# A change to a kernel

A Trainium2 kernel in raw Bass. Each change is traced through the code before it is run; then its result is given, and at the end why.

## The kernel

This version passes the check below. Parts that the changes do not touch are left out, as marked.

~~~python
from contextlib import ExitStack
import concourse.bass as bass
from concourse import mybir
P = 128
F32 = mybir.dt.float32
I32 = mybir.dt.int32
BF16 = mybir.dt.bfloat16
ALU = mybir.AluOpType
ACT = mybir.ActivationFunctionType
AX = mybir.AxisListType
ds = bass.ds
CHUNKS_PER_GROUP = 7
LAG = 5
EPS = 1e-5
def gnn_moe(nc, x, src_t, dst_t, dst_first, wgt_t, w_nbr, w_own, bias, Wr, br, ln_g, ln_b, W1, b1, W2, b2, out):
    D = x.shape[1]
    NT = x.shape[0] // P
    N = 3125
    NROW = NT * P
    NCH = src_t.shape[1]
    CG = CHUNKS_PER_GROUP
    NG = NCH // CG
    NIT = NG // 2
    E = b1.shape[0]
# ... lines 25 to 30 stand in the diff
    TRASH = NROW
    assert NCH == 2 * NIT * CG and NT == TG * NTG and KD == 2 and MT % 4 == 0
    assert LAG + 2 < NIT < NT + LAG
    ctx = ExitStack()
    with ctx:
        def sb(name, cols, dt=F32, parts=P):
            return ctx.enter_context(nc.sbuf_tensor(name, [parts, cols], dt))
        def bank(name, n=1):
            return ctx.enter_context(nc.psum_tensor(name, [P, n, 512], F32))
        def sem(name):
# ... lines 41 to 48 stand in the diff
        def early(cols):
            cut[0] += cols
            assert cut[0] <= E * KH * D
            return w2_sb[:, cut[0] - cols:cut[0]]
        agg_t = early(KD * AW)
# ... lines 54 to 77 stand in the diff
        eps_sb = sb("eps_sb", 1)
        bias_sb = sb("bias_sb", D)
        br_sb = sb("br_sb", E)
        wr_sb = sb("wr_sb", KD * E)
        lng_sb, lnb_sb = sb("lng_sb", KD * E), sb("lnb_sb", KD * E)
        stat = sb("stat", 2 * TG * 6)
        mv = sb("mv", NT * 2)
# ... lines 85 to 93 stand in the diff
        slot_i = sb("slot_i", 2 * NT, I32)
        part_i = sb("part_i", 4 * NT, I32)
# ... lines 96 to 121 stand in the diff
        least_ready = sem("least_ready")
        edge_tables, bad_summed, bad_ready = sem("edge_tables"), sem("bad_summed"), sem("bad_ready")
        gathered = [sem(f"gathered{k}") for k in range(2 * CG)]
        staged = [sem(f"staged{k}") for k in range(2)]
        s_ready, group_done, group_added = sem("s_ready"), sem("group_done"), sem("group_added")
        r_gathered = [sem(f"r_gathered{k}") for k in range(CG)]
        r_staged, r_s, r_done, r_added, r_shift = (
            sem("r_staged"), sem("r_s"), sem("r_done"), sem("r_added"), sem("r_shift"))
# ... lines 130 to 133 left out
        z_ready, stat2, var2, std2, rstd2, zn_scale, zn_ready, zn_out = (
            sem("z_ready"), sem("stat2"), sem("var2"), sem("std2"), sem("rstd2"), sem("zn_scale"), sem("zn_ready"),
            sem("zn_out"))
        z_tr, z_copied, logit_done, logit_added = (
            sem("z_tr"), sem("z_copied"), sem("logit_done"), sem("logit_added"))
        carried, pool_carried = sem("carried"), sem("pool_carried")
# ... lines 140 to 151 stand in the diff
        @block.sync
        def _(sp):
            for g in range(NTG):
# ... lines 155 to 158 left out
            sp.dma_start(wown_sb.rearrange("p (k n) -> p k n", k=KD),
                         w_own.rearrange("(k p) n -> p k n", p=P)).then_inc(small_in, 16)
            sp.dma_start(bias_sb[:, :], bias.rearrange("(a n) -> a n", a=1).to_broadcast([P, D])
                         ).then_inc(small_in, 16)
            sp.dma_start(br_sb[:, :], br.rearrange("(a n) -> a n", a=1).to_broadcast([P, E])
                         ).then_inc(small_in, 16)
# ... lines 165 to 193 stand in the diff
                        sp.wait_ge(group_done, 2 * i + half + 1)
                        stage(2 * i + 2 + half, half)
                if tile:
# ... lines 197 to 210 stand in the diff
            n = 0
            for t, v in ((ident, 0.0), (lower, 1.0), (ones, 1.0), (eps_sb, EPS)):
                pool.memset(t[:, :], v).then_inc(pool_step, 1)
# ... lines 214 to 226 left out
            pool.iota(node_id[:, :], [[P, NT]], base=1, channel_multiplier=1,
                      allow_small_or_imprecise_dtypes=True).then_inc(consts_ready, 1)
            pool.iota(trash_id[:, :], [[1, 1]], base=TRASH + 1, channel_multiplier=1,
                      allow_small_or_imprecise_dtypes=True).then_inc(consts_ready, 1)
            pool.iota(early_g[:, NG:2 * NG], [[P, NIT], [0, 2]], base=(1 - LAG) * P, channel_multiplier=0,
                      allow_small_or_imprecise_dtypes=True).then_inc(least_ready, 1)
            def gather(to, at, done):
                pool.indirect_dma_start(out=to, out_offset=None, in_=xn_dram,
                                        in_offset=bass.IndirectOffsetOnAxis(ap=at, axis=0)).then_inc(done, 16)
            pool.wait_ge(xn_out, 16 * NTG)
            pool.wait_ge(bad_ready, 1)
            bad = pool.value_load(bad_i[0:1, 0:1], min_val=0, max_val=1)
            with pool.If(bad):
                with pool.Fori(0, NT) as w:
                    with pool.Fori(0, NG) as g:
                        pool.wait_ge(r_done, w * NG + g + 1)
                        pool.dma_start(r_stage[:, :], src_t[:, ds(g * CG, CG)]).then_inc(r_staged, 16)
# ... lines 244 to 261 left out
            def rows(a, k):
                if not (isinstance(a, int) and a < 4):
                    pool.wait_ge(m_tr, a - 3)
                pool.tensor_copy(gat_stage[:, k:k + 1], slot_idx[:, ds(a, 1)]).then_inc(m_staged, 1)
                pool.wait_ge(m_staged, a + 1)
                pool.sem_inc(pool_carried, 1)
                pool.indirect_dma_start(
# ... lines 269 to 275 stand in the diff
                if not (isinstance(a, int) and a == 0):
                    pool.wait_ge(m_sum, 16 * a)
# ... lines 278 to 297 stand in the diff
            def step(ins):
# ... lines 299 to 316 stand in the diff
            step(dve.tensor_reduce(n_bad[:, 1:2], early_g[:, 0:NG], AX.X, ALU.add))
            step(dve.tensor_tensor(n_bad[:, 0:1], n_bad[:, 0:1], n_bad[:, 1:2], ALU.add))
            dve.tensor_scalar(n_bad[:, 2:3], n_bad[:, 0:1], -1.0, float(NCH + NG), ALU.mult, ALU.add
                              ).then_inc(edge_tables, 1)
            dve.wait_ge(bad_summed, 1)
# ... lines 322 to 353 stand in the diff
                    s = half * CG + k
                    last = dve.tensor_scalar(S[:, s * P:(s + 1) * P], iota_f[:, :], table[:, ds(c0 + k, 1)],
                                             wgt_sb[:, ds(c0 + k, 1)], ALU.is_equal, ALU.mult)
                last.then_inc(done, 1)
# ... lines 358 to 361 left out
            with dve.If(bad):
                dve.sem_inc(r_added, 1)
                dve.sem_inc(r_shift, 1)
                with dve.Fori(0, NT) as w:
                    with dve.Fori(0, NG) as g:
                        dve.wait_ge(r_done, w * NG + g + 1)
                        dve.wait_ge(r_shift, w + 1)
                        one_hots(rest, g * CG, 0, r_s)
# ... lines 370 to 384 stand in the diff
                dve.wait_ge(nbr_done, t + 1)
                dve.tensor_tensor(at, at, ps_o[:, 0, 0:D], ALU.add).then_inc(half_sum, 1)
                dve.wait_ge(half_sum, t + 1)
                dve.tensor_tensor(at, at, bias_sb[:, :], ALU.add).then_inc(x1_ready, 1)
# ... lines 389 to 394 left out
            def z_of(t):
                dve.wait_ge(std1, t + 1)
                dve.reciprocal(rs2[:, 0:1], rs2[:, 0:1]).then_inc(rstd1, 1)
                dve.wait_ge(rstd1, t + 1)
# ... lines 399 to 409 stand in the diff
            def zn_scale_of(t):
                dve.wait_ge(std2, t + 1)
                dve.reciprocal(rs2[:, 1:2], rs2[:, 1:2]).then_inc(rstd2, 1)
# ... lines 413 to 419 left out
            def iteration(i, chunks, norm, tile):
                if norm:
                    own_norm_of(i - LAG)
                if tile:
                    x1_of(i - LAG - 1)
                if chunks:
                    if not (isinstance(i, int) and i == 0):
                        dve.wait_ge(group_done, 2 * i - 1)
                    one_hots(rel, i * (2 * CG), 0, s_ready)
                if tile:
                    z_of(i - LAG - 1)
                if chunks:
                    if not (isinstance(i, int) and i == 0):
                        dve.wait_ge(group_done, 2 * i)
                    one_hots(rel, i * (2 * CG) + CG, 1, s_ready)
                if tile:
                    zn_scale_of(i - LAG - 1)
                if chunks:
                    for half in range(2):
                        g = 2 * i + half
                        base = dve.value_load(first_sb[0:1, ds(g, 1)], min_val=0, max_val=NROW)
                        dve.wait_ge(group_done, g + 1)
                        if not (isinstance(g, int) and g == 0):
                            dve.wait_ge(group_added, g)
                        sums(base, half, group_added)
                if tile:
                    logits_of(i - LAG - 1)
# ... lines 447 to 494 left out
            cnt, start, tiles, upto, tbase, off = per_e
# ... lines 496 to 510 left out
            for k, mask in enumerate((m1, m2)):
# ... lines 512 to 514 left out
                at = slot_i[:, k * NT:(k + 1) * NT]
                dve.tensor_scalar(part_i[:, 2 * k * NT:(2 * k + 1) * NT], at, 7, None, ALU.arith_shift_right)
                step(dve.tensor_scalar(part_i[:, (2 * k + 1) * NT:(2 * k + 2) * NT], at, P - 1, None, ALU.bitwise_and))
            step(dve.tensor_copy(place[:, :], part_i[:, :]))
            step(dve.tensor_scalar(tile_e[:, :], iota_f[:, 0:MT], tbase[:, 1:2], None, ALU.is_ge))
# ... lines 520 to 547 stand in the diff
                    if n == 0 and not (isinstance(a, int) and a == 0):
# ... lines 549 to 584 stand in the diff
                act.wait_ge(group_added, 2 * t + 2 * LAG)
                act.activation(tile_t[:, 0:KD * P].rearrange("p (k n) -> p k n", k=KD),
                               agg_v[:, :, ds(t * P, P)], ACT.Copy).then_inc(agg_copied, 1)
                act.wait_ge(own_tr, t + 1)
                act.activation(tile_t[:, KD * P:2 * KD * P], ps_t[:, 0, 0:KD * P], ACT.Copy).then_inc(own_copied, 1)
            def iteration(i, norm, tile):
                t = i - LAG - 1
                if tile:
                    act.wait_ge(var1, t + 1)
                    act.activation(rs2[:, 0:1], mv2[:, 1:2], ACT.Sqrt, bias=eps_sb[:, :]).then_inc(std1, 1)
                if norm:
                    copies(i - LAG)
                if tile:
                    act.wait_ge(var2, t + 1)
                    act.activation(rs2[:, 1:2], mv2[:, 3:4], ACT.Sqrt, bias=eps_sb[:, :]).then_inc(std2, 1)
# ... lines 600 to 611 stand in the diff
                iteration(i, True, True)
            def last_copies(t):
# ... lines 614 to 626 left out
            def scaled(a, k):
                e = act.value_load(tile_ei[0:1, ds(a, 1)], min_val=0, max_val=E - 1)
                act.wait_ge(m_tr, a + 1)
                if not (isinstance(a, int) and a < 2):
                    act.wait_ge(m_h, 2 * a - 2)
                for d in range(KD):
                    last = act.activation(xe_t[:, (k * KD + d) * P:(k * KD + d + 1) * P],
                                          ps_t[:, 0, d * P:(d + 1) * P], ACT.Identity,
                                          bias=lnb_sb[:, ds(e + d * E, 1)], scale=lng_sb[:, ds(e + d * E, 1)])
# ... lines 636 to 654 stand in the diff
            pe.wait_ge(consts_ready, 7)
            pe.matmul(ps_l[:, 0, 0:1], ones[:, :], n_bad[:, 2:3], start=True, stop=True).then_inc(bad_summed, 1)
            pe.wait_ge(small_in, 7 * 16)
            def products(half, rows_in, count, ready, count_s, free, count_f, done):
                for k in range(CG):
# ... lines 660 to 665 left out
                    for d in range(KD):
                        last = pe.matmul(ps_agg[:, 2 * half + d, 0:P], G[:, s * D + d * P:s * D + (d + 1) * P],
# ... lines 668 to 678 left out
            def group(i, half):
                first = isinstance(i, int) and i == 0
                products(half, gathered, 16 * i + 16, s_ready, 2 * i + half + 1,
                         group_added, None if first else 2 * i + half - 1, group_done)
            def own_transpose(t):
# ... lines 684 to 686 left out
                for d in range(KD):
                    last = pe.transpose(ps_t[:, 0, d * P:(d + 1) * P], one_tile[:, d * P:(d + 1) * P], ident[:, :])
                last.then_inc(own_tr, 1)
            def node_product(t):
# ... lines 691 to 694 left out
                for j, w in ((0, wnbr_sb), (1, wown_sb)):
                    for d in range(KD):
                        last = pe.matmul(ps_o[:, 0, 0:D], tile_t[:, (j * KD + d) * P:(j * KD + d + 1) * P],
                                         w[:, d * D:(d + 1) * D], start=(j + d == 0), stop=(j + d == KD))
                last.then_inc(nbr_done, 1)
            def z_transpose(t):
# ... lines 701 to 703 left out
                for d in range(KD):
                    last = pe.transpose(ps_l[:, 0, d * P:(d + 1) * P], zt[:, d * P:(d + 1) * P], ident[:, :])
                last.then_inc(z_tr, 1)
            def logits_of(t):
# ... lines 708 to 710 left out
                for d in range(KD):
                    last = pe.matmul(ps_l[:, 1, 0:E], z_t[:, d * P:(d + 1) * P], wr_sb[:, d * E:(d + 1) * E],
                                     start=(d == 0), stop=(d == KD - 1))
                last.then_inc(logit_done, 1)
            def iteration(i, chunks, norm, tile):
                if norm:
                    own_transpose(i - LAG)
                if chunks:
                    group(i, 0)
                if norm:
                    node_product(i - LAG)
                if tile:
                    z_transpose(i - LAG - 1)
                if chunks:
                    group(i, 1)
                if tile:
                    logits_of(i - LAG - 1)
# ... lines 728 to 734 left out
            with pe.Fori(NIT, NT + LAG) as i:
                iteration(i, False, True, True)
            iteration(NT + LAG, False, False, True)
# ... lines 738 to 761 stand in the diff
                    pe.wait_ge(m_xt, a)
                for d in range(KD):
                    last = pe.transpose(ps_t[:, 0, d * P:(d + 1) * P], xe[:, k * D + d * P:k * D + (d + 1) * P],
                                        ident[:, :])
                last.then_inc(m_tr, 1)
            def layer1(a, k, e):
# ... lines 768 to 789 stand in the diff
                    pe.wait_ge(m_gelu, 2 * a + n + 1)
                    if not (isinstance(a, int) and a == 0):
                        pe.wait_ge(m_htc, 2 * a - 1 + n)
                    for j in range(4):
                        last = pe.transpose(ps_ht[:, n, j * P:(j + 1) * P],
# ... lines 795 to 797 left out
            def tile(a, k, rows_ahead):
                if rows_ahead is not None:
                    rows_t(a + 1, (k + 1) % 4, rows_ahead)
                layer1(a, k % 2, expert(a))
                if not (isinstance(a, int) and a == 0):
                    layer2(a - 1, expert(a - 1))
# ... lines 804 to 815 stand in the diff
    import concourse.bacc as bacc
    from concourse.bass_utils import run_bass_kernel_spmd
    n, d = x.shape
    rows = -(-n // P) * P
    per_it = 2 * CHUNKS_PER_GROUP * P
    edges = -(-len(src) // per_it) * per_it
    experts, _, hidden = L0_ffn_W1.shape
# ... lines 823 to 825 left out
    arrays = {
# ... lines 827 to 832 left out
        "Wr": np.ascontiguousarray(np.asarray(L0_ffn_Wr).reshape(-1, P, experts).transpose(1, 0, 2).reshape(P, -1)),
        "br": np.asarray(L0_ffn_br),
# ... lines 835 to 844 stand in the diff
    args = [nc.dram_tensor(k, v.shape, mybir.dt.from_np(v.dtype), kind="ExternalInput").ap()
            for k, v in arrays.items()]
# ... lines 847 to 850 left out
~~~

## The check

Each version is built for the chip and then run in the instruction-level simulator with its race detector on. The run must end, and the outputs must be finite and agree with the reference within bounds. A version can fail by a data race, a semaphore race, a deadlock, NaN or inf, wrong values, a read of memory that it has not written, or a refusal by the build. The simulator fills memory that was never written with NaN and refuses most reads of bytes that still belong to an earlier tile. The race detector takes semaphore waits and drains, with what follows from them, as order. Queue order serves between TensorE's matmuls and transposes, except in the row-tile case below; on another engine it does not order a compute instruction's write after an earlier compute instruction's read, whatever the distance. It also counts as data races, when nothing orders them, two engines on one PSUM bank and 32-partition quadrant, reads included; two matmuls from different row tiles of one tiling mode into one bank and quadrant; and two Pool instructions in which different Q7 cores both read or both write the same 16 partitions, the cores being counted from each operand's start partition. A wait on an engine's compute instruction covers its earlier compute instructions. Most reads of SBUF or PSUM bytes last written under another tensor's name are refused, padding included.

## Change 1, to the kernel above

~~~diff
--- before.py
+++ after.py
@@ -25,6 +25,7 @@
     H = b1.shape[1]
     KD, KH = D // P, H // P
     MT = (2 * N + E * (P - 1)) // P
+    SURE = 2 * N // P // 4 * 4
     TG = 5
     NTG = NT // TG
     AW = NROW + P
@@ -41,8 +42,6 @@
             return ctx.enter_context(nc.semaphore(name))
         xn_dram = nc.dram_tensor("xn_dram", [NROW, D], F32).ap()
         ex_dram = nc.dram_tensor("ex_dram", [NROW + P, D], F32).ap()
-        b1s_dram = nc.dram_tensor("b1s_dram", [3, E * H], BF16).ap()
-        b2s_dram = nc.dram_tensor("b2s_dram", [3, E * D], BF16).ap()
         w1_sb = sb("w1_sb", E * KD * H)
         w2_sb = sb("w2_sb", E * KH * D)
         cut = [0]
@@ -54,24 +53,31 @@
         agg_v = agg_t.rearrange("p (k n) -> p k n", k=KD)
         xs = early(NT * D)
         wnbr_sb, wown_sb = early(KD * D), early(KD * D)
-        xg_stage = early(TG * D)
-        b1s_sb = sb("b1s_sb", E * H, BF16, 3)
-        b2s_sb = sb("b2s_sb", E * D, BF16, 3)
+        b2_sb = sb("b2_sb", E * D)
+        b1_sb = sb("b1_sb", E * H)
+        cut_b = [0]
+        def early_b(cols):
+            cut_b[0] += cols
+            assert cut_b[0] <= E * H
+            return b1_sb[:, cut_b[0] - cols:cut_b[0]]
+        S = early_b(2 * CG * P)
+        wgt_sb = early_b(NCH)
+        rel = early_b(NCH)
+        rest = early_b(NCH)
+        inside = early_b(NCH)
+        one_tile = early_b(D)
+        tile_t = early_b(2 * KD * P)
+        zt, zn, z_t = early_b(D), early_b(D), early_b(KD * P)
+        xg_stage = [early_b(TG * D), early(TG * D)]
         G = sb("G", 2 * CG * D)
-        S = sb("S", 2 * CG * P)
         dst_sb = sb("dst_sb", NCH, I32)
         first_sb = sb("first_sb", NG, I32)
-        wgt_sb = sb("wgt_sb", NCH)
-        rel = sb("rel", NCH)
-        rest = sb("rest", NCH)
-        inside = sb("inside", NCH)
         early_g = sb("early_g", 2 * NG)
         idx_stage, r_stage = sb("idx_stage", 2 * CG, I32), sb("r_stage", CG, I32)
         n_bad = sb("n_bad", 3)
         good = sb("good", 1)
         bad_i = sb("bad_i", 1, I32)
         ident, iota_f, ones, lower = sb("ident", P), sb("iota_f", P), sb("ones", P), sb("lower", P)
-        ones3 = sb("ones3", P, BF16, 3)
         iota_e, iota_e8 = sb("iota_e", NT * E), sb("iota_e8", NT * E)
         node_id = sb("node_id", NT)
         trash_id = sb("trash_id", 1)
@@ -85,9 +91,6 @@
         rstd = sb("rstd", NT)
         mv2, rs2 = sb("mv2", 4), sb("rs2", 2)
         nmr = sb("nmr", 1)
-        one_tile = sb("one_tile", D)
-        tile_t = sb("tile_t", 2 * KD * P)
-        zt, zn, z_t = sb("zt", D), sb("zn", D), sb("z_t", KD * P)
         logit = sb("logit", NT * E)
         small = [sb(f"small{i}", NT * E) for i in range(7)]
         per = [sb(f"per{i}", NT) for i in range(10)]
@@ -96,26 +99,23 @@
         place = sb("place", 4 * NT)
         per_e = [sb(f"per_e{i}", E) for i in range(6)]
         cnt_i = sb("cnt_i", 2 * E, I32)
-        hot_row, hot_tile = sb("hot_row", 2 * P), sb("hot_tile", 2 * 2 * MT)
+        hot_row, hot_tile = G[:, 0:2 * TG * P], G[:, 2 * TG * P:2 * TG * P + 4 * TG * MT]
         tok = sb("tok", 2 * MT)
         slot_idx = sb("slot_idx", MT, I32)
         tile_e, tile_ei = sb("tile_e", MT), sb("tile_ei", MT, I32)
+        tile_used, last_tile = sb("tile_used", MT, I32), sb("last_tile", 1, I32)
         gat_stage, sca_stage = sb("gat_stage", 4, I32), sb("sca_stage", 2, I32)
         hid, hid_t, xe, xe_t = G[:, 0:H], G[:, H:2 * H], G[:, 2 * H:2 * H + 4 * D], G[:, 2 * H + 4 * D:2 * H + 6 * D]
-        y = sb("y", 2 * D)
-        bpart = sb("bpart", 2 * (E * H // P))
-        bsplit = sb("bsplit", 3 * (E * H // P), BF16)
-        b2part = sb("b2part", 2 * (E * D // P))
-        b2split = sb("b2split", 3 * (E * D // P), BF16)
+        y = sb("y", 3 * D)
         ps_agg = bank("ps_agg", 4)
         ps_t = bank("ps_t")
         ps_o = bank("ps_o")
         ps_l = bank("ps_l", 2)
         ps_h, ps_ht = ps_agg[:, 0:2, :], ps_agg[:, 2:4, :]
         x_in = [sem(f"x_in{g}") for g in range(NTG)]
-        edges_in, small_in, w1_in, w2_in = sem("edges_in"), sem("small_in"), sem("w1_in"), sem("w2_in")
-        parts_in, parts_out, parts_back = sem("parts_in"), sem("parts_out"), sem("parts_back")
-        consts_ready, ones3_ready = sem("consts_ready"), sem("ones3_ready")
+        edges_in, small_in = sem("edges_in"), sem("small_in")
+        w1_in, w2_in, b1_in, b2_in = sem("w1_in"), sem("w2_in"), sem("b1_in"), sem("b2_in")
+        consts_ready = sem("consts_ready")
         dve_step, pool_step = sem("dve_step"), sem("pool_step")
         var_ready, std_ready = sem("var_ready"), sem("std_ready")
         xn_ready, xn_out = sem("xn_ready"), sem("xn_out")
@@ -140,12 +140,13 @@
         trash_zero, trash_out = sem("trash_zero"), sem("trash_out")
         shifted, exp_ready, masks_ready, ranks_ready = (
             sem("shifted"), sem("exp_ready"), sem("masks_ready"), sem("ranks_ready"))
-        hot_ready, hot_used, slots_ready = sem("hot_ready"), sem("hot_used"), sem("slots_ready")
+        hot_eq, hot_ids, hot_ready, hot_used, slots_ready = (
+            sem("hot_eq"), sem("hot_ids"), sem("hot_ready"), sem("hot_used"), sem("slots_ready"))
         m_staged, m_sstaged = sem("m_staged"), sem("m_sstaged")
         m_gath = [sem(f"m_gath{k}") for k in range(4)]
         m_tr, m_xt, m_h, m_gelu, m_ht, m_htc, m_y, m_yw = (
             sem("m_tr"), sem("m_xt"), sem("m_h"), sem("m_gelu"), sem("m_ht"), sem("m_htc"), sem("m_y"), sem("m_yw"))
-        m_sum = sem("m_sum")
+        m_sum, m_hb, m_yb = sem("m_sum"), sem("m_hb"), sem("m_yb")
         x_v = x.rearrange("(g t p) d -> g p t d", g=NTG, p=P)
         xn_v = xn_dram.rearrange("(g t p) d -> g p t d", g=NTG, p=P)
         block = ctx.enter_context(nc.Block())
@@ -165,29 +166,24 @@
             sp.dma_start(wr_sb[:, :], Wr).then_inc(small_in, 16)
             sp.dma_start(lng_sb[:, :], ln_g).then_inc(small_in, 16)
             sp.dma_start(lnb_sb[:, :], ln_b).then_inc(small_in, 16)
-            sp.dma_start(bpart[:, 0:E * H // P], b1.rearrange("e (q n) -> (e q) n", q=P // E)).then_inc(parts_in, 16)
-            sp.dma_start(b2part[:, 0:E * D // P], b2.rearrange("e (q n) -> (e q) n", q=P // E)).then_inc(parts_in, 16)
             for g in range(NTG):
                 sp.wait_ge(xn_ready, g + 1)
-                sp.dma_start(xn_v[g], xg_stage.rearrange("p (t d) -> p t d", t=TG)).then_inc(xn_out, 16)
+                sp.dma_start(xn_v[g], xg_stage[g % 2].rearrange("p (t d) -> p t d", t=TG)).then_inc(xn_out, 16)
             def stage(g, half):
                 sp.dma_start(idx_stage[:, half * CG:(half + 1) * CG], src_t[:, ds(g * CG, CG)]
                              ).then_inc(staged[half], 16)
             stage(0, 0)
             stage(1, 1)
-            for e in range(E):
-                sp.dma_start(w1_sb[:, e * KD * H:(e + 1) * KD * H], W1[:, e, :]).then_inc(w1_in, 16)
+            sp.dma_start(b2_sb[:, :], b2.rearrange("(a e) n -> a (e n)", a=1).to_broadcast([P, E * D])
+                         ).then_inc(b2_in, 16)
             sp.wait_ge(trash_zero, 1)
             sp.dma_start(ex_dram[TRASH:TRASH + P, :], y[:, 0:D]).then_inc(trash_out, 16)
             sp.dma_start(out[TRASH:TRASH + P, :], y[:, 0:D]).then_inc(trash_out, 16)
-            sp.wait_ge(parts_out, 6 * 16)
-            sp.dma_start(b1s_sb[:, :], b1s_dram).then_inc(parts_back, 16)
-            sp.dma_start(b2s_sb[:, :], b2s_dram).then_inc(parts_back, 16)
             def store(t):
                 sp.wait_ge(x1_ready, t + 1)
                 sp.dma_start(out[ds(t * P, P), :], xs[:, ds(t * D, D)]).then_inc(x1_out, 16)
                 sp.wait_ge(zn_ready, t + 1)
-                sp.dma_start(ex_dram[ds(t * P, P), :], zn[:, :]).then_inc(zn_out, 16)
+                sp.dma_start(ex_dram[ds(t * P, P), :], zn).then_inc(zn_out, 16)
             def iteration(i, chunks, tile):
                 if chunks:
                     for half in range(2):
@@ -197,14 +193,22 @@
                     store(i - LAG - 1)
             with sp.Fori(0, LAG + 1) as i:
                 iteration(i, True, False)
-            with sp.Fori(LAG + 1, NIT - 1) as i:
+            with sp.Fori(LAG + 1, LAG + 1 + E * KD) as i:
+                iteration(i, True, True)
+                sp.dma_start(w1_sb[:, ds((i - LAG - 1) * H, H)], W1[:, ds((i - LAG - 1) * H, H)]).then_inc(w1_in, 16)
+            with sp.Fori(LAG + 1 + E * KD, NIT - 1) as i:
                 iteration(i, True, True)
             with sp.Fori(NIT - 1, NT + LAG + 1) as i:
                 iteration(i, False, True)
             sp.wait_ge(x1_out, 16 * NT)
+            sp.wait_ge(zn_out, 16 * NT)
             sp.wait_ge(nbr_done, NT)
-            for e in range(E):
-                sp.dma_start(w2_sb[:, e * KH * D:(e + 1) * KH * D], W2[:, e, :]).then_inc(w2_in, 16)
+            sp.wait_ge(logit_done, NT)
+            with sp.Fori(0, E) as e:
+                sp.dma_start(b1_sb[:, ds(e * H, H)], b1[ds(e, 1), :].to_broadcast([P, H])).then_inc(b1_in, 16)
+                sp.dma_start(w2_sb[:, ds(e * (KH * D), KH * D)], W2[:, ds(e * (KH * D), KH * D)]).then_inc(w2_in, 16)
+                sp.wait_ge(b1_in, e * 16 + 16)
+                sp.wait_ge(w2_in, e * 16 + 16)
             sp.wait_ge(trash_out, 32)
         @block.gpsimd
         def _(pool):
@@ -269,7 +273,7 @@
                     out=xe[:, k * D:(k + 1) * D], out_offset=None, in_=ex_dram,
                     in_offset=bass.IndirectOffsetOnAxis(ap=gat_stage[:, k:k + 1], axis=0),
                 ).then_inc(m_gath[k], 16)
-            def add_rows(a, k):
+            def add_rows(a, k, b):
                 pool.tensor_copy(sca_stage[:, k:k + 1], slot_idx[:, ds(a, 1)]).then_inc(m_sstaged, 1)
                 pool.wait_ge(m_sstaged, a + 1)
                 pool.wait_ge(m_yw, a + 1)
@@ -278,20 +282,29 @@
                 pool.sem_inc(pool_carried, 1)
                 pool.indirect_dma_start(
                     out=out, out_offset=bass.IndirectOffsetOnAxis(ap=sca_stage[:, k:k + 1], axis=0),
-                    in_=y[:, k * D:(k + 1) * D], in_offset=None, compute_op=ALU.add,
+                    in_=y[:, b * D:(b + 1) * D], in_offset=None, compute_op=ALU.add,
                 ).then_inc(m_sum, 16)
+            def used(a):
+                return pool.value_load(tile_used[0:1, a:a + 1], min_val=0, max_val=1)
             for a in range(4):
                 rows(a, a)
             for a in range(4):
                 rows(a + 4, a)
-                add_rows(a, a % 2)
-            with pool.Fori(1, MT // 4 - 1) as i:
+                add_rows(a, a % 2, a % 2)
+            with pool.Fori(1, SURE // 4 - 1) as i:
                 for k in range(4):
                     rows(4 * i + (k + 4), k)
-                    add_rows(4 * i + k, k % 2)
-            for a in range(MT - 4, MT):
-                add_rows(a, a % 2)
-            pool.wait_ge(m_sum, 16 * MT)
+                    add_rows(4 * i + k, k % 2, k % 2)
+            for a in range(SURE - 4, MT):
+                if a + 4 < MT:
+                    with pool.If(used(a + 4)):
+                        rows(a + 4, a % 4)
+                if a < SURE:
+                    add_rows(a, a % 2, 2 if a == SURE - 1 else a % 2)
+                else:
+                    with pool.If(used(a)):
+                        add_rows(a, a % 2, 2)
+            pool.wait_ge(m_sum, 16 * pool.value_load(last_tile[0:1, 0:1], min_val=SURE, max_val=MT - 1) + 16)
         @block.vector
         def _(dve):
             steps = [0]
@@ -299,18 +312,16 @@
                 steps[0] += 1
                 ins.then_inc(dve_step, 1)
                 dve.wait_ge(dve_step, steps[0])
-            dve.memset(ones3[:, :], 1.0).then_inc(ones3_ready, 1)
-            step(dve.memset(agg_t, 0.0))
             dve.wait_ge(edges_in, 48)
-            step(dve.tensor_tensor(rel[:, :].rearrange("p (g k) -> p g k", k=CG),
+            step(dve.tensor_tensor(rel.rearrange("p (g k) -> p g k", k=CG),
                                    dst_sb[:, :].rearrange("p (g k) -> p g k", k=CG),
                                    first_sb[:, :].rearrange("p (g k) -> p g k", k=1).to_broadcast([P, NG, CG]),
                                    ALU.subtract))
-            dve.tensor_scalar(inside[:, :], rel[:, :], 0.0, None, ALU.is_ge)
-            step(dve.tensor_scalar(rest[:, :], rel[:, :], float(P), None, ALU.is_lt))
-            step(dve.tensor_tensor(inside[:, :], inside[:, :], rest[:, :], ALU.mult))
-            dve.tensor_copy(rest[:, :], dst_sb[:, :])
-            dve.tensor_reduce(n_bad[:, 0:1], inside[:, :], AX.X, ALU.add)
+            dve.tensor_scalar(inside, rel, 0.0, None, ALU.is_ge)
+            step(dve.tensor_scalar(rest, rel, float(P), None, ALU.is_lt))
+            step(dve.tensor_tensor(inside, inside, rest, ALU.mult))
+            dve.tensor_copy(rest, dst_sb[:, :])
+            dve.tensor_reduce(n_bad[:, 0:1], inside, AX.X, ALU.add)
             dve.wait_ge(consts_ready, 7)
             dve.wait_ge(least_ready, 1)
             step(dve.tensor_tensor(early_g[:, 0:NG], first_sb[:, :], early_g[:, NG:2 * NG], ALU.is_ge))
@@ -322,32 +333,32 @@
             dve.tensor_scalar(good[:, :], ps_l[:, 0, 0:1], 0.0, None, ALU.is_equal)
             step(dve.tensor_scalar(bad_i[:, :], ps_l[:, 0, 0:1], 1.0, None, ALU.min))
             dve.sem_inc(bad_ready, 1)
-            for g in range(NTG):
+            def row_stats(g):
                 dve.wait_ge(x_in[g], 16)
+                o = g % 2 * TG * 6
                 for t in range(TG):
-                    last = dve.bn_stats(stat[:, t * 6:t * 6 + 6], xs[:, (g * TG + t) * D:(g * TG + t + 1) * D])
+                    last = dve.bn_stats(stat[:, o + t * 6:o + t * 6 + 6],
+                                        xs[:, (g * TG + t) * D:(g * TG + t + 1) * D])
                 step(last)
                 for t in range(TG):
-                    last = dve.bn_aggr(mv[:, 2 * (g * TG + t):2 * (g * TG + t) + 2], stat[:, t * 6:t * 6 + 6])
+                    last = dve.bn_aggr(mv[:, 2 * (g * TG + t):2 * (g * TG + t) + 2], stat[:, o + t * 6:o + t * 6 + 6])
                 last.then_inc(var_ready, 1)
-                dve.wait_ge(var_ready, g + 1)
+            row_stats(0)
+            for g in range(NTG):
+                if g + 1 < NTG:
+                    if g:
+                        dve.wait_ge(var_ready, g)
+                    row_stats(g + 1)
                 dve.wait_ge(std_ready, g + 1)
                 step(dve.reciprocal(rstd[:, g * TG:(g + 1) * TG], rstd[:, g * TG:(g + 1) * TG]))
-                if g:
-                    dve.wait_ge(xn_out, 16 * g)
+                if g > 1:
+                    dve.wait_ge(xn_out, 16 * (g - 1))
                 for t in range(TG):
                     c = g * TG + t
-                    last = dve.tensor_scalar(xg_stage[:, t * D:(t + 1) * D], xs[:, c * D:(c + 1) * D],
+                    last = dve.tensor_scalar(xg_stage[g % 2][:, t * D:(t + 1) * D], xs[:, c * D:(c + 1) * D],
                                              mv[:, 2 * c:2 * c + 1], rstd[:, c:c + 1], ALU.subtract, ALU.mult)
                 last.then_inc(xn_ready, 1)
-            dve.wait_ge(parts_in, 32)
-            for part, split, n in ((bpart, bsplit, E * H // P), (b2part, b2split, E * D // P)):
-                a, b = part[:, 0:n], part[:, n:2 * n]
-                step(dve.tensor_copy(split[:, 0:n], a))
-                step(dve.tensor_tensor(b, a, split[:, 0:n], ALU.subtract))
-                step(dve.tensor_copy(split[:, n:2 * n], b))
-                step(dve.tensor_tensor(a, b, split[:, n:2 * n], ALU.subtract))
-                dve.tensor_copy(split[:, 2 * n:3 * n], a).then_inc(parts_in, 1)
+            step(dve.memset(agg_t, 0.0))
             dve.wait_ge(small_in, 7 * 16)
             def one_hots(table, c0, half, done):
                 for k in range(CG):
@@ -370,15 +381,15 @@
                         dve.wait_ge(r_done, w * NG + g + 2)
                         dve.wait_ge(r_added, w * NG + g + 1)
                         sums(w * P, 0, r_added)
-                    dve.tensor_scalar(rest[:, :], rest[:, :], float(-P), None, ALU.add).then_inc(r_shift, 1)
+                    dve.tensor_scalar(rest, rest, float(-P), None, ALU.add).then_inc(r_shift, 1)
                 dve.wait_ge(r_added, NT * NG + 1)
-            dve.tensor_scalar(wgt_sb[:, :], wgt_sb[:, :], good[:, 0:1], None, ALU.mult)
+            dve.tensor_scalar(wgt_sb, wgt_sb, good[:, 0:1], None, ALU.mult)
             step(dve.tensor_scalar(first_sb[:, :], first_sb[:, :], float(-NROW), good[:, 0:1], ALU.add, ALU.mult))
             step(dve.tensor_scalar(first_sb[:, :], first_sb[:, :], float(NROW), None, ALU.add))
             def own_norm_of(t):
                 if not (isinstance(t, int) and t == 0):
                     dve.wait_ge(own_tr, t)
-                dve.tensor_scalar(one_tile[:, :], xs[:, ds(t * D, D)], mv[:, ds(2 * t, 1)], rstd[:, ds(t, 1)],
+                dve.tensor_scalar(one_tile, xs[:, ds(t * D, D)], mv[:, ds(2 * t, 1)], rstd[:, ds(t, 1)],
                                   ALU.subtract, ALU.mult).then_inc(own_norm, 1)
             def x1_of(t):
                 at = xs[:, ds(t * D, D)]
@@ -399,11 +410,11 @@
                 if not (isinstance(t, int) and t == 0):
                     dve.wait_ge(z_tr, t)
                     dve.wait_ge(zn_ready, t)
-                dve.tensor_scalar(zt[:, :], xs[:, ds(t * D, D)], mv2[:, 0:1], rs2[:, 0:1],
+                dve.tensor_scalar(zt, xs[:, ds(t * D, D)], mv2[:, 0:1], rs2[:, 0:1],
                                   ALU.subtract, ALU.mult).then_inc(z_ready, 1)
                 dve.wait_ge(z_ready, t + 1)
                 dve.sem_inc(carried, 1)
-                dve.bn_stats(stat[:, 6:12], zt[:, :]).then_inc(stat2, 1)
+                dve.bn_stats(stat[:, 6:12], zt).then_inc(stat2, 1)
                 dve.wait_ge(stat2, t + 1)
                 dve.sem_inc(carried, 1)
                 dve.bn_aggr(mv2[:, 2:4], stat[:, 6:12]).then_inc(var2, 1)
@@ -520,28 +531,48 @@
             for e in range(2, E):
                 step(dve.scalar_tensor_tensor(out=tile_e[:, :], in0=iota_f[:, 0:MT], scalar=tbase[:, e:e + 1],
                                               in1=tile_e[:, :], op0=ALU.is_ge, op1=ALU.add))
+            dve.tensor_scalar(tile_used[:, :], iota_f[:, 0:MT], upto[:, E - 1:E], None, ALU.is_lt)
+            dve.tensor_scalar(last_tile[:, :], upto[:, E - 1:E], -1.0, None, ALU.add)
             step(dve.tensor_copy(tile_ei[:, :], tile_e[:, :]))
-            def slots_of(t, first):
+            def per_tile(v, t0, n):
+                return v[:, ds(t0, TG)].rearrange("p (t a) -> p t a", a=1).to_broadcast([P, TG, n])
+            def iotas(n):
+                return iota_f[:, 0:n].rearrange("p (a n) -> p a n", a=1).to_broadcast([P, TG, n])
+            def slots_of(g, first):
                 for k, wv in enumerate((w1v, w2v)):
                     if not first:
-                        dve.wait_ge(hot_used, 2 * t + k - 1)
-                    o = k * 2 * MT
-                    dve.tensor_scalar(hot_row[:, k * P:(k + 1) * P], iota_f[:, :],
-                                      place[:, ds((2 * k + 1) * NT + t, 1)], None, ALU.is_equal)
-                    dve.tensor_scalar(hot_tile[:, o:o + MT], iota_f[:, 0:MT], place[:, ds(2 * k * NT + t, 1)],
-                                      tokv[:, ds(t, 1)], ALU.is_equal, ALU.mult)
-                    dve.tensor_scalar(hot_tile[:, o + MT:o + 2 * MT], iota_f[:, 0:MT],
-                                      place[:, ds(2 * k * NT + t, 1)], wv[:, ds(t, 1)], ALU.is_equal, ALU.mult
-                                      ).then_inc(hot_ready, 1)
+                        dve.wait_ge(hot_used, 2 * g + k - 1)
+                    rows3 = hot_row[:, k * TG * P:(k + 1) * TG * P].rearrange("p (t n) -> p t n", t=TG)
+                    both = hot_tile[:, 2 * k * TG * MT:2 * (k + 1) * TG * MT].rearrange(
+                        "p (t a n) -> p t a n", t=TG, a=2)
+                    ids3, wgt3 = both[:, :, 0, :], both[:, :, 1, :]
+                    dve.tensor_tensor(wgt3, iotas(MT), per_tile(place, g * TG + 2 * k * NT, MT), ALU.is_equal
+                                      ).then_inc(hot_eq, 1)
+                    dve.tensor_tensor(rows3, iotas(P), per_tile(place, g * TG + (2 * k + 1) * NT, P), ALU.is_equal)
+                    dve.wait_ge(hot_eq, 2 * g + k + 1)
+                    dve.tensor_tensor(ids3, wgt3, per_tile(tokv, g * TG, MT), ALU.mult).then_inc(hot_ids, 1)
+                    dve.wait_ge(hot_ids, 2 * g + k + 1)
+                    dve.tensor_tensor(wgt3, wgt3, per_tile(wv, g * TG, MT), ALU.mult).then_inc(hot_ready, 1)
             slots_of(0, True)
-            with dve.Fori(1, NT) as t:
-                slots_of(t, False)
-            dve.wait_ge(hot_used, 2 * NT)
+            with dve.Fori(1, NTG) as g:
+                slots_of(g, False)
+            dve.wait_ge(hot_used, 2 * NTG)
             step(dve.tensor_copy(tok[:, :], ps_o[:, 0, 0:2 * MT]))
             step(dve.tensor_scalar(tile_e[:, :], tok[:, 0:MT], 0.0, trash_id[:, :], ALU.is_equal, ALU.mult))
             step(dve.scalar_tensor_tensor(out=tile_e[:, :], in0=tile_e[:, :], scalar=-1.0, in1=tok[:, 0:MT],
                                           op0=ALU.add, op1=ALU.add))
             dve.tensor_copy(slot_idx[:, :], tile_e[:, :]).then_inc(slots_ready, 1)
+            def expert(a):
+                return dve.value_load(tile_ei[0:1, ds(a, 1)], min_val=0, max_val=E - 1)
+            def add_b1(a):
+                e = expert(a)
+                dve.wait_ge(b1_in, e * 16 + 16)
+                for n in range(2):
+                    dve.wait_ge(m_h, 2 * a + n + 1)
+                    if n == 0 and not (isinstance(a, int) and a == 0):
+                        dve.wait_ge(m_ht, 2 * a)
+                    dve.tensor_tensor(hid[:, n * 512:(n + 1) * 512], ps_h[:, n, :],
+                                      b1_sb[:, ds(e * H + n * 512, 512)], ALU.add).then_inc(m_hb, 1)
             def hidden_copy(a):
                 for n in range(2):
                     dve.wait_ge(m_ht, 2 * a + n + 1)
@@ -549,36 +580,46 @@
                         dve.wait_ge(m_y, a)
                     dve.tensor_copy(hid_t[:, n * 512:(n + 1) * 512], ps_ht[:, n, :]).then_inc(m_htc, 1)
             def weigh(a, k):
+                at = y[:, k * D:(k + 1) * D]
+                e = expert(a)
                 dve.wait_ge(m_y, a + 1)
                 if not (isinstance(a, int) and a < 2):
-                    dve.wait_ge(m_sum, 16 * a - 16)
-                dve.tensor_scalar(y[:, k * D:(k + 1) * D], ps_o[:, 0, 0:D], tok[:, ds(a + MT, 1)], None, ALU.mult
-                                  ).then_inc(m_yw, 1)
+                    dve.wait_ge(m_sum, 16 * a if k == 2 else 16 * a - 16)
+                dve.tensor_tensor(at, ps_o[:, 0, 0:D], b2_sb[:, ds(e * D, D)], ALU.add).then_inc(m_yb, 1)
+                dve.wait_ge(m_yb, a + 1)
+                dve.tensor_scalar(at, at, tok[:, ds(a + MT, 1)], None, ALU.mult).then_inc(m_yw, 1)
+            def used(a):
+                return dve.value_load(tile_used[0:1, a:a + 1], min_val=0, max_val=1)
             dve.wait_ge(trash_out, 32)
+            dve.wait_ge(b2_in, 16)
+            add_b1(0)
             hidden_copy(0)
+            add_b1(1)
             weigh(0, 0)
             hidden_copy(1)
-            weigh(1, 1)
-            with dve.Fori(1, MT // 2) as i:
+            with dve.Fori(1, SURE // 2) as i:
                 for k in range(2):
+                    add_b1(2 * i + k)
+                    weigh(2 * i + (k - 1), (k + 1) % 2)
                     hidden_copy(2 * i + k)
-                    weigh(2 * i + k, k)
+            for a in range(SURE, MT):
+                with dve.If(used(a)):
+                    add_b1(a)
+                    weigh(a - 1, 2)
+                    hidden_copy(a)
+            weigh(dve.value_load(last_tile[0:1, 0:1], min_val=SURE, max_val=MT - 1), 2)
         @block.scalar
         def _(act):
             act.dma_start(dst_sb[:, :], dst_t).then_inc(edges_in, 16)
-            act.dma_start(wgt_sb[:, :], wgt_t).then_inc(edges_in, 16)
+            act.dma_start(wgt_sb, wgt_t).then_inc(edges_in, 16)
             act.dma_start(first_sb[:, :], dst_first.to_broadcast([P, NG])).then_inc(edges_in, 16)
             act.wait_ge(consts_ready, 1)
+            act.activation(rs2[:, 0:1], eps_sb[:, :], ACT.Sqrt)
             for g in range(NTG):
                 act.wait_ge(var_ready, g + 1)
                 v = mv[:, 2 * g * TG:2 * (g + 1) * TG]
                 act.activation(rstd[:, g * TG:(g + 1) * TG], v[:, 1:2 * TG:2], ACT.Sqrt, bias=eps_sb[:, :]
                                ).then_inc(std_ready, 1)
-            act.wait_ge(parts_in, 34)
-            for split, dram, n in ((bsplit, b1s_dram, E * H // P), (b2split, b2s_dram, E * D // P)):
-                for j in range(3):
-                    act.dma_start(dram[j:j + 1, :].rearrange("a (p n) -> (a p) n", p=P),
-                                  split[:, j * n:(j + 1) * n]).then_inc(parts_out, 16)
             def copies(t):
                 if not (isinstance(t, int) and t == 0):
                     act.wait_ge(nbr_done, t)
@@ -600,12 +641,12 @@
                     act.wait_ge(zn_scale, t + 1)
                     if not (isinstance(t, int) and t == 0):
                         act.wait_ge(zn_out, 16 * t)
-                    act.activation(zn[:, :], zt[:, :], ACT.Identity, bias=nmr[:, 0:1], scale=rs2[:, 1:2]
+                    act.activation(zn, zt, ACT.Identity, bias=nmr[:, 0:1], scale=rs2[:, 1:2]
                                    ).then_inc(zn_ready, 1)
                     act.wait_ge(z_tr, t + 1)
                     if not (isinstance(t, int) and t == 0):
                         act.wait_ge(logit_done, t)
-                    act.activation(z_t[:, :], ps_l[:, 0, 0:KD * P], ACT.Copy).then_inc(z_copied, 1)
+                    act.activation(z_t, ps_l[:, 0, 0:KD * P], ACT.Copy).then_inc(z_copied, 1)
             iteration(LAG, True, False)
             iteration(LAG + 1, True, True)
             with act.Fori(LAG + 2, NIT) as i:
@@ -636,19 +677,24 @@
                 last.then_inc(m_xt, 1)
             def gelu(a):
                 for n in range(2):
-                    act.wait_ge(m_h, 2 * a + n + 1)
-                    if n == 0 and not (isinstance(a, int) and a == 0):
-                        act.wait_ge(m_ht, 2 * a)
-                    act.activation(hid[:, n * 512:(n + 1) * 512], ps_h[:, n, :], ACT.Gelu).then_inc(m_gelu, 1)
+                    act.wait_ge(m_hb, 2 * a + n + 1)
+                    half = hid[:, n * 512:(n + 1) * 512]
+                    act.activation(half, half, ACT.Gelu).then_inc(m_gelu, 1)
+            def used(a):
+                return act.value_load(tile_used[0:1, a:a + 1], min_val=0, max_val=1)
             scaled(0, 0)
             scaled(1, 1)
             gelu(0)
-            with act.Fori(1, MT // 2) as i:
+            with act.Fori(1, SURE // 2) as i:
                 scaled(2 * i, 0)
                 gelu(2 * i - 1)
                 scaled(2 * i + 1, 1)
                 gelu(2 * i)
-            gelu(MT - 1)
+            for a in range(SURE, MT):
+                with act.If(used(a)):
+                    scaled(a, a % 2)
+                    gelu(a - 1)
+            gelu(act.value_load(last_tile[0:1, 0:1], min_val=SURE, max_val=MT - 1))
         @block.tensor
         def _(pe):
             pe.wait_ge(edge_tables, 1)
@@ -738,24 +784,26 @@
             pe.wait_ge(masks_ready, 1)
             pe.matmul(ps_l[:, 0, 0:NT * E], lower[:, :], small[3][:, :], start=True, stop=True)
             pe.matmul(ps_l[:, 1, 0:NT * E], ones[:, :], small[3][:, :], start=True, stop=True).then_inc(ranks_ready, 1)
-            def slots_of(t, first, final):
+            def slots_of(g, first, final):
                 for k in range(2):
-                    pe.wait_ge(hot_ready, 2 * t + k + 1)
-                    pe.matmul(ps_o[:, 0, 0:2 * MT], hot_row[:, k * P:(k + 1) * P],
-                              hot_tile[:, k * 2 * MT:(k + 1) * 2 * MT], start=(first and k == 0),
-                              stop=(final and k == 1), skip_group_check=True).then_inc(hot_used, 1)
+                    pe.wait_ge(hot_ready, 2 * g + k + 1)
+                    for j in range(TG):
+                        c = k * TG + j
+                        last = pe.matmul(ps_o[:, 0, 0:2 * MT], hot_row[:, c * P:(c + 1) * P],
+                                         hot_tile[:, c * 2 * MT:(c + 1) * 2 * MT], start=(first and c == 0),
+                                         stop=(final and c == 2 * TG - 1), skip_group_check=True)
+                    last.then_inc(hot_used, 1)
             pe.wait_ge(half_sum, NT)
             slots_of(0, True, False)
-            with pe.Fori(1, NT - 1) as t:
-                slots_of(t, False, False)
-            slots_of(NT - 1, False, True)
+            with pe.Fori(1, NTG - 1) as g:
+                slots_of(g, False, False)
+            slots_of(NTG - 1, False, True)
             pe.wait_ge(slots_ready, 1)
-            pe.wait_ge(w1_in, 16 * E)
-            pe.wait_ge(w2_in, 16 * E)
-            pe.wait_ge(parts_back, 32)
-            pe.wait_ge(ones3_ready, 1)
+            pe.wait_ge(w1_in, 16 * E * KD)
             def expert(a):
                 return pe.value_load(tile_ei[0:1, ds(a, 1)], min_val=0, max_val=E - 1)
+            def used(a):
+                return pe.value_load(tile_used[0:1, a:a + 1], min_val=0, max_val=1)
             def rows_t(a, k, n):
                 pe.wait_ge(m_gath[k], n)
                 if not (isinstance(a, int) and a == 0):
@@ -768,22 +816,21 @@
                 pe.wait_ge(m_xt, a + 1)
                 for n in range(2):
                     if not (isinstance(a, int) and a == 0):
-                        pe.wait_ge(m_gelu, 2 * a - 1 + n)
-                    pe.matmul(ps_h[:, n, :], ones3[:, :], b1s_sb[:, ds(e * H + n * 512, 512)], start=True, stop=False)
+                        pe.wait_ge(m_hb, 2 * a - 1 + n)
                     for d in range(KD):
                         last = pe.matmul(ps_h[:, n, :], xe_t[:, (k * KD + d) * P:(k * KD + d + 1) * P],
                                          w1_sb[:, ds(e * (KD * H) + d * H + n * 512, 512)],
-                                         start=False, stop=(d == KD - 1))
+                                         start=(d == 0), stop=(d == KD - 1))
                     last.then_inc(m_h, 1)
             def layer2(a, e):
                 if not (isinstance(a, int) and a == 0):
-                    pe.wait_ge(m_yw, a)
-                pe.matmul(ps_o[:, 0, 0:D], ones3[:, :], b2s_sb[:, ds(e * D, D)], start=True, stop=False)
+                    pe.wait_ge(m_yb, a)
+                pe.wait_ge(w2_in, e * 16 + 16)
                 for j in range(KH):
                     if j % 4 == 0:
                         pe.wait_ge(m_htc, 2 * a + j // 4 + 1)
                     last = pe.matmul(ps_o[:, 0, 0:D], hid_t[:, j * P:(j + 1) * P],
-                                     w2_sb[:, ds(e * (KH * D) + j * D, D)], start=False, stop=(j == KH - 1))
+                                     w2_sb[:, ds(e * (KH * D) + j * D, D)], start=(j == 0), stop=(j == KH - 1))
                 last.then_inc(m_y, 1)
             def hidden_t(a):
                 for n in range(2):
@@ -804,12 +851,22 @@
                 hidden_t(a)
             for a in range(4):
                 tile(a, a, 32 if a == 3 else 16)
-            with pe.Fori(1, MT // 4 - 1) as i:
+            with pe.Fori(1, SURE // 4 - 1) as i:
                 for k in range(4):
                     tile(4 * i + k, k, 16 * i + (32 if k == 3 else 16))
-            for k in range(4):
-                tile(MT - 4 + k, k, None if k == 3 else 4 * MT)
-            layer2(MT - 1, expert(MT - 1))
+            for a in range(SURE - 4, SURE - 1):
+                tile(a, a % 4, 16 * ((a + 1) // 4) + 16)
+            for a in range(SURE - 1, MT):
+                if a + 1 < MT:
+                    with pe.If(used(a + 1)):
+                        rows_t(a + 1, (a + 1) % 4, 16 * ((a + 1) // 4) + 16)
+                if a < SURE:
+                    tile(a, a % 4, None)
+                else:
+                    with pe.If(used(a)):
+                        tile(a, a % 4, None)
+            last = pe.value_load(last_tile[0:1, 0:1], min_val=SURE, max_val=MT - 1)
+            layer2(last, expert(last))
 def kernel(x, src, dst, edge_weight, L0_gnn_w_nbr, L0_gnn_w_own, L0_gnn_bias, L0_ffn_Wr, L0_ffn_br, L0_ffn_ln_g,
            L0_ffn_ln_b, L0_ffn_W1, L0_ffn_b1, L0_ffn_W2, L0_ffn_b2):
     import numpy as np
@@ -835,10 +892,10 @@
         "ln_g": np.ascontiguousarray(np.asarray(L0_ffn_ln_g).reshape(experts, -1, P).transpose(2, 1, 0).reshape(P, -1)),
         "ln_b": np.ascontiguousarray(np.asarray(L0_ffn_ln_b).reshape(experts, -1, P).transpose(2, 1, 0).reshape(P, -1)),
         "W1": np.ascontiguousarray(np.asarray(L0_ffn_W1).reshape(experts, -1, P, hidden).transpose(2, 0, 1, 3)
-                                   .reshape(P, experts, -1)),
+                                   .reshape(P, -1)),
         "b1": np.asarray(L0_ffn_b1),
         "W2": np.ascontiguousarray(np.asarray(L0_ffn_W2).reshape(experts, -1, P, d).transpose(2, 0, 1, 3)
-                                   .reshape(P, experts, -1)),
+                                   .reshape(P, -1)),
         "b2": np.asarray(L0_ffn_b2),
     }
     nc = bacc.Bacc("TRN2", target_bir_lowering=False, num_devices=1)
~~~

### Trace

1. Hunks in order.
- `SURE = 2 * N // P // 4 * 4`: static tile count.
- `b1s_dram`, `b2s_dram`, the bf16 splits and `ones3` go.
- `b2_sb` and `b1_sb` arrive. `early_b` places S, wgt_sb, rel, rest, inside, one_tile, tile_t, zt, zn, z_t and `xg_stage[0]` inside `b1_sb`. `xg_stage[1]` stays inside `w2_sb`.
- `hot_row` and `hot_tile` move into G; `tile_used` and `last_tile` are new; y has three slots.
- Semaphores: parts_* go; b1_in, b2_in, hot_eq, hot_ids, m_hb and m_yb arrive.
- SP: alternating xn stores, w1 loads spread over the loop, w2/b1 loads per expert.
- Pool: conditional tail tiles, third y slot.
- DVE: `row_stats` one group ahead, later agg memset, grouped one-hots, `add_b1`, `weigh` in two steps.
- ACT: warm-up Sqrt, gelu in place. PE: five matmuls per hot step, no bias matmuls, conditional tail. Host: W1 and W2 flattened.

2. Sizes. N=3125 gives NT=25, NTG=5. The halves of 512 give H=1024, with D=256, KD=2, KH=8. E is not printed; E=8 fits `MT % 4 == 0`: MT = 7266//128 = 56. SURE = 48. The edge count is not printed either; NIT=28 and NCH=392 are assumed below, within the asserts.

3. Does `early` fit? 6656 + 6400 + 1024 + 1280 = 15360, against 16384. `early_b`: 1792 + 1568 + 256 + 512 + 768 + 1280 = 6176, against 8192. Added SBUF bytes are about 42 KB and removed ones about 43 KB, so total space does not grow.

4. Do the b1 and w2 loads overwrite live data? SP waits x1_out 400, zn_out 400, nbr_done 25 and logit_done 25. S, one_tile, tile_t, zt and z_t are read by PE no later than the logits. zn is read by the stores that zn_out counts. ACT's read of zt ends before zn_ready, which SP awaited. xs is covered by x1_out and the PE chain. Closed by the four waits.

5. w1 loads: i = 6..21 gives sixteen blocks of H, and PE waits `16 * E * KD` = 256, the total. Per expert, SP waits b1_in and w2_in at e*16+16 before the next pair, so an intermediate value has one meaning there.

6. `row_stats`. g=0 fills stat[0:30], and row_stats(1) fills stat[30:60]. In trip g=1 `wait_ge(var_ready, 1)` precedes row_stats(2), which reuses stat[0:30]. In trip 3, var_ready 3 precedes row_stats(4), covering the aggregation of group 2. mv of group g is read after std_ready g+1, which ACT raises after var_ready g+1. The last aggregation is covered by std_ready 5 before stat[6:12] is reused. Safe.

7. Is `xg_stage[g % 2]` free when DVE rewrites it? Trip 0: DVE writes buffer 0, xn_ready=1, and SP issues store 0 with `.then_inc(xn_out, 16)`. Trip 1: `if g > 1` skips the wait, DVE writes buffer 1, xn_ready=2. SP's loop waits only `xn_ready, g + 1`, so store 1 is issued whether or not store 0 has landed. Both stores increment xn_out.

8. Trip 2: DVE waits `xn_out, 16 * (g - 1)` = 16 and then writes buffer 0, which store 0 reads. With two stores outstanding, 16 may be made of 15 increments from store 0 and one from store 1. The Trainium skill, under DMA, states exactly this: two DMAs in flight on one semaphore let the wait for the earlier one pass on the later one's engine completions. Even with whole increments of 16, store 1 could supply them first.

9. Could both stores sharing the SP queue close this? The same DMA page says completion is not FIFO per issuing engine, and that placing DMAs on one queue is no substitute for waiting on the semaphore. No SP wait on xn_out stands between the stores.

10. Could another wait close it? Between stores 0 and 1 DVE runs row_stats(1), a reciprocal and five tensor_scalars. They wait x_in, var_ready, std_ready and dve_step, none of which depends on store 0. Pool's wait for 80 comes only after all five. Trip 3 waits 32 with stores 0, 1 and 2 issued, and trip 4 waits 48 with four issued; both have the same defect. The removed form waited `16 * g`, the total issued before trip g, so this is new. Other overlapping transfers use separate semaphores: `staged[half]`, `gathered`, `m_gath`. This one stays open.

11. One-hots in G: columns 0:1280 and 1280:2400, below 3584. PE reads block c = k*TG+j of 2*MT, matching ids then weights. Reuse waits hot_used 2g+k-1, the same k of the previous group. hot_eq and hot_ids order the in-place steps. Tile gathers overlap hot_tile columns only in 2048:2400, and need slot_idx, made after hot_used 10; Pool's own wait for it is in left-out lines.

12. FFN. add_b1(a) waits m_h 2a+n+1 and, before overwriting hid, m_ht 2a. PE's layer1(a) waits m_hb 2a-1+n before rewriting ps_h. layer2(a) waits m_yb a, and m_yb is raised by the add, the only reader of ps_o. DVE in a middle trip does add_b1(a), weigh(a-1), hidden_copy(a); PE does layer1(a), layer2(a-1), hidden_t(a). No cycle appears.

13. Tail. 6250 rows need at least 49 tiles, so last_tile ≥ 48 = SURE, agreeing with min_val; the maximum is 55. Tile 47 uses y slot 2 on both sides, and weigh with k == 2 waits m_sum 16a, all earlier adds. Pool gathers in fixed code to 47, then conditionally. The gather count for tile 48 in slot 0 is 16*12+16 = 208, its thirteenth gather. Consistent.

14. The warm-up Sqrt writes rs2[:,0:1]; its next writer waits var1, which follows DVE's std_ready waits. The PSUM reads of `add_b1` and `weigh` go one per DVE instruction, with hid or y as SBUF output. Nothing illegal found.

15. Weighing: arithmetic, space and tail accounting hold. The xn_out wait is the open fault. It is met early, in the second normalisation trips, and two unordered increments can satisfy it on the printed code. The forecast is a semaphore race report; the accompanying overwrite of `xg_stage[0]` would be a data race by the same cause. Some doubt remains over how finely the simulator treats two stores of one queue.

Verdict before the run: it fails with a semaphore race (chance of passing: 17 in 100).

### Result

The version failed with a semaphore race.

~~~text
SemaphoreRace: DVE (I-1103) waits for semaphore $117 xn_out >= 16, which can be met by SP (I-65) (incremented it to 16) and also by SP (I-67) (incremented it to 32): on hardware the wait may pass after either.
~~~

## Trying a fix

Steps 7 to 10 found it: the named wait is trip 2's `xn_out, 16 * (g - 1)` on DVE, and I-65 and I-67 on SP are stores 0 and 1. A repair needs a count per `xg_stage` buffer, so both stores can remain in flight.

~~~diff
--- before.py
+++ after.py
@@ -119,5 +119,5 @@
         dve_step, pool_step = sem("dve_step"), sem("pool_step")
         var_ready, std_ready = sem("var_ready"), sem("std_ready")
-        xn_ready, xn_out = sem("xn_ready"), sem("xn_out")
+        xn_ready, xn_out = sem("xn_ready"), [sem(f"xn_out{k}") for k in range(2)]
         least_ready = sem("least_ready")
         edge_tables, bad_summed, bad_ready = sem("edge_tables"), sem("bad_summed"), sem("bad_ready")
@@ -169,5 +169,5 @@
             for g in range(NTG):
                 sp.wait_ge(xn_ready, g + 1)
-                sp.dma_start(xn_v[g], xg_stage[g % 2].rearrange("p (t d) -> p t d", t=TG)).then_inc(xn_out, 16)
+                sp.dma_start(xn_v[g], xg_stage[g % 2].rearrange("p (t d) -> p t d", t=TG)).then_inc(xn_out[g % 2], 16)
             def stage(g, half):
                 sp.dma_start(idx_stage[:, half * CG:(half + 1) * CG], src_t[:, ds(g * CG, CG)]
@@ -238,5 +238,6 @@
                 pool.indirect_dma_start(out=to, out_offset=None, in_=xn_dram,
                                         in_offset=bass.IndirectOffsetOnAxis(ap=at, axis=0)).then_inc(done, 16)
-            pool.wait_ge(xn_out, 16 * NTG)
+            for k in range(2):
+                pool.wait_ge(xn_out[k], 16 * ((NTG + 1 - k) // 2))
             pool.wait_ge(bad_ready, 1)
             bad = pool.value_load(bad_i[0:1, 0:1], min_val=0, max_val=1)
@@ -353,5 +354,5 @@
                 step(dve.reciprocal(rstd[:, g * TG:(g + 1) * TG], rstd[:, g * TG:(g + 1) * TG]))
                 if g > 1:
-                    dve.wait_ge(xn_out, 16 * (g - 1))
+                    dve.wait_ge(xn_out[g % 2], 16 * (g // 2))
                 for t in range(TG):
                     c = g * TG + t
~~~

DVE now waits 16, 16 and 32 in trips 2, 3 and 4, each the whole count issued on that buffer's semaphore; its next store follows the wait through `xn_ready`. Pool waits 48 and 32, all five stores. One semaphore is added and no SBUF. Remaining risks are a left-out line that uses `xn_out` as one semaphore, and a later fault in the conditional tail that the early report hid. Neither is visible in the printed code. Chance of passing: 77 in 100.

The patched version passed the check.

The pass confirms that one semaphore per buffer removes the reported race and that the conditional tail behind it also passes; the patched version was not run on a chip. The patch cures the fault: both stores may remain in flight, and DVE still prepares one buffer while the other is stored. It gives up no part of the change, at the price of one more semaphore. Another place to mend is SP's store loop: a wait there for `xn_out` at `16 * g` before store g would order each store's increments after the earlier ones, but would let only one store be in flight (not run).

## Why change 1 failed

The deciding rule comes from the Trainium skill's DMA page: where two DMAs in flight share a semaphore, a wait for less than both can be filled by the other's engine completions, and a shared queue does not put their completions in order. An increment that the wait does not count is safe when it is ordered after the wait or after the increments that it counts. Before the change, DVE's wait for `16 * g` counted every store issued, so no rival existed.

A chip could be harmed too: DVE could overwrite `xg_stage[0]` while store 0 still reads it, corrupting `xn_dram` (not run).

The trace in hindsight. The forecast was right. Steps 7 and 8 decided it: both stores increment `xn_out`, and the wait at g=2 is for 16.

Step 10 is false in "Between stores 0 and 1 DVE runs row_stats(1)": `row_stats(1)` runs in trip 0, before store 0 is released, and `row_stats(2)` runs between them. The conclusion stands, because that call's waits do not depend on store 0 either. Step 10 is also too broad in "Other overlapping transfers use separate semaphores": the stores on `x1_out` and the loads on `w1_in` share one each, and are safe because the printed lines wait for each only at its full total. Step 15 is false in "in the second normalisation trips": the first such wait is at g=2, the third trip.

Step 2 guessed E, NIT and NCH. Step 11 left Pool's wait for `slots_ready` to left-out lines. The result settles step 15's doubt: the simulator does count two stores of one queue as rival increments. It did not report the data race that step 15 expected beside it. The pass of the patched version agrees with steps 11 to 14, which found no second fault.

To carry over. When one staging buffer becomes two and the reuse wait is relaxed by one transfer, count the DMAs in flight on that semaphore at the wait. If it asks for less than all issued increments, and nothing orders the uncounted ones after the wait or after the counted ones, the wait can pass too early. Give each buffer its own semaphore, or order the transfers.
